# A change to a kernel

A Trainium2 kernel in raw Bass. Each change is traced through the code before it is run; then its result is given, and at the end why.

## The inputs

From the reference program:

~~~python
kernel_name = 'mk_prb_d2_jaxref_r4_85ad11'
~~~

The reference program's inputs, by name, type and shape:

~~~text
L0_attn_encodings: float32 [8, 1024, 256]
L0_attn_attn_W: float32 [256, 768]
L0_attn_attn_b: float32 [768]
L0_attn_out_W: float32 [256, 256]
L0_attn_out_b: float32 [256]
L0_ffn_router_w: float32 [256, 8]
L0_ffn_router_b: float32 [8]
L0_ffn_expert_w: float32 [8, 256, 256]
L0_ffn_expert_b: float32 [8, 256]
L1_attn_W1: float32 [512, 256]
L1_attn_b1: float32 [512]
L1_attn_W2: float32 [256, 512]
L1_attn_b2: float32 [256]
L1_attn_Wq: float32 [256, 256]
L1_attn_Wk: float32 [256, 256]
L1_attn_Wv: float32 [256, 256]
L1_attn_Wo: float32 [256, 256]
L1_ffn_W_exp: float32 [256, 1024]
L1_ffn_b_exp: float32 [1024]
L1_ffn_up_weights: float32 [10, 512, 2, 2]
L1_ffn_up_bias: float32 [1024]
L1_ffn_down_weights: float32 [10, 512, 2, 2]
L1_ffn_W_con: float32 [1024, 256]
L1_ffn_b_con: float32 [256]
L1_ffn_down_bias: float32 [256]
~~~

## The kernel

This version passes the check below. Parts that the changes do not touch are left out, as marked.

~~~python
from contextlib import ExitStack
import numpy as np
import concourse.bass as bass
from concourse import mybir
F32 = mybir.dt.float32
BF16 = mybir.dt.bfloat16
ALU = mybir.AluOpType
ACT = mybir.ActivationFunctionType
AX = mybir.AxisListType.X
P = 128
NB, T, D = 8, 1024, 256
H, HS = 16, 16
QH = 4
NQ = H // QH
TT = T // P
KC = D // P
NE = 8
FH = 1024
HT = FH // P
MH = 2 * D
MT = MH // P
STAGES = 10
HALF = 512
BLK = HS
Q_ORDER = (0, 0, 1, 0, 2, 1)
K_ORDER = (0, 1, 0, 2, 0, 1)
SROWS = BLK * len(Q_ORDER)
MROWS = 3
SCALE = HS ** -0.5
NEG = -1.0e30
BIG = 3.0e38
VC = HS + 1
LN_EPS = 1e-5
EPS = 1e-6
FIRST_AHEAD = 1.3
BUTTER_RATE = 0.15
class Counter:
    def __init__(self, sem):
        self.sem, self.n = sem, 0
    def add(self, by):
        self.n += by
        return self, self.n
class Lane:
    cost = 0.0
    def __init__(self, name, counter, price):
        self.name, self.counter, self.queue, self.known, self.price = name, counter, [], {}, price
    def wait(self, *marks):
        for m in marks:
            if m is None:
                continue
            counter, value = m
            if self.known.get(id(counter), 0) < value:
                self.known[id(counter)] = value
                self.queue.append(lambda eng, s=counter.sem, v=value: eng.wait_ge(s, v))
    def do(self, fn, *marks, done=None, by=1, signal=True, price=None):
        self.wait(*marks)
        Lane.cost += self.price if price is None else price
        if not signal:
            self.queue.append(lambda eng: fn(eng))
            return None
        counter = done or self.counter
        mark = counter.add(by)
        self.queue.append(lambda eng, s=counter.sem: fn(eng).then_inc(s, by))
        return mark
    def run(self, eng):
        for step in self.queue:
            step(eng)
class Memory:
    def __init__(self, nc, ctx):
        self.nc, self.ctx, self.held = nc, ctx, {}
    def get(self, name, make):
        if name not in self.held:
            self.held[name] = make()
        return self.held[name]
def two_layers(mem, a, out, plan):
    nc, ctx = mem.nc, mem.ctx
    def sb(name, shape, dt=F32):
        return mem.get(name, lambda: ctx.enter_context(nc.sbuf_tensor(name, shape, dt)))
    def bank(name):
        return mem.get(name, lambda: ctx.enter_context(nc.psum_tensor(name, [P, HALF], F32)))
    def sem(name):
        return Counter(mem.get(name, lambda: ctx.enter_context(nc.semaphore(name))))
# ... lines 83 to 86 left out
    sp = Lane("sp", None, 20)
    pe_scores, pe_max = sem("pe_scores"), sem("pe_max")
    act_exp, dve_max = sem("act_exp"), sem("dve_max")
    weights_in = sem("weights_in")
    def load(dst, src, counter, *marks):
        return sp.do(lambda e: e.dma_start(dst, src), *marks, done=counter, by=16)
    max_bank = [bank("max0"), bank("max1")]
    score_bank = [bank("score0"), bank("score1")]
    pv_bank = [bank("pv0"), bank("pv1")]
    chain_bank, bulk_bank = bank("chain"), bank("bulk")
    max_free, score_free, pv_free = [None, None], [None, None], [None, None]
    free = {"chain": None, "bulk": None}
    ident, ident_bf = sb("ident", [P, P]), sb("ident_bf", [P, P], BF16)
    causal = sb("causal", [P, P], BF16)
    ones_row = sb("ones_row", [1, P])
    power = sb("power", [P, 2, TT])
    w0qk, b0qk = sb("w0qk", [P, KC, NQ, P]), sb("b0qk", [P, NQ])
    w0v, b0v = sb("w0v", [P, KC, D]), sb("b0v", [P, D])
    w0o, b0o = sb("w0o", [P, KC, D]), sb("b0o", [1, D])
    rw, rb = sb("rw", [P, KC, NE]), sb("rb", [P, NE])
    expert_b = sb("expert_b", [NE, D])
    first_wins = sb("first_wins", [P, TT, NE])
    w1qk, w1v, w1o = sb("w1qk", [P, KC, NQ, P]), sb("w1v", [P, KC, D]), sb("w1o", [P, KC, D])
    wm1, bm1, wm1c = sb("wm1", [P, KC, MH]), sb("bm1", [P, MT]), sb("wm1c", [P, MT])
    wm2, bm2, eta = sb("wm2", [P, MT, 2, P]), sb("bm2", [P, 2]), sb("eta", [P, 2])
    wexp, bexp = sb("wexp", [P, KC, FH]), sb("bexp", [P, HT])
    upb = sb("upb", [P, HT])
    wcon = sb("wcon", [P, HT, D])
    bcon = sb("bcon", [1, D])
    w_expert = [sb(f"w_expert{i}", [P, KC, D]) for i in range(2)]
    qstack = [sb(f"qstack{i}", [P, QH, T], BF16) for i in range(3)]
    kstack = [sb(f"kstack{i}", [P, QH, T], BF16) for i in range(3)]
    values = [sb(f"values{i}", [P, TT, H, VC]) for i in range(2)]
    prob = [sb(f"prob{i}", [P, QH, HALF]) for i in range(2)]
    srcT = [sb(f"srcT{i}", [P, KC, T]) for i in range(2)]
    normT = sb("normT", [P, KC, T])
    acc = [sb(f"acc{i}", [P, TT, D]) for i in range(2)]
    tok = [sb(f"tok{i}", [P, TT, D]) for i in range(2)]
    part = [sb(f"part{i}", [P, T], BF16) for i in range(3)]
    rest, gated = sb("rest", [P, HALF]), sb("gated", [P, HALF])
    hid = sb("hid", [P, 4 * HALF])
    metric = sb("metric", [P, 2, T])
    turned = sb("turned", [P, HALF])
    maxes = [sb(f"maxes{i}", [P, 2, QH, TT]) for i in range(2)]
    negmax = sb("negmax", [P, QH * TT])
    mrest = sb("mrest", [QH * TT, P])
    mpart = [sb("mpart", [QH * TT, 3, P], BF16)] * 2
    stats, mv = sb("stats", [P, TT, 6]), sb("mv", [P, TT, 2])
    small = sb("small", [P, 12, TT])
    rstd = sb("rstd", [P, TT])
    recip = sb("recip", [P, 4, QH])
    logit = sb("logit", [P, TT, NE])
    lwork = sb("lwork", [P, TT, NE])
    lmax, lsum = sb("lmax", [P, TT]), sb("lsum", [P, TT])
    gate_w = [sb(f"gate_w{i}", [P, TT, NE]) for i in range(2)]
    gateT = sb("gateT", [NE, T])
    x1_dram = mem.get("x1", lambda: nc.dram_tensor("x1_scratch", [NB, P, TT, D], F32, kind="Internal").ap())
    bf_w = metric[:, :, :].rearrange("p a b -> p (a b)").rearrange("p (c j) -> p c j", c=4)
    bf_t = hid[:, :].rearrange("p (c j) -> p c j", c=4)
    bias_row, dbias = normT[0:1, 0, :], normT[0:1, 1, 0:D]
    def bcast(ap, n, p=P):
        return ap.rearrange("(o n) -> o n", o=1).to_broadcast((p, n))
    W = {}
    def weight(name, dst, src):
        W[name] = load(dst, src, weights_in)
# ... lines 152 to 179 left out
    all_weights = (weights_in, weights_in.n)
    zeroed = pool.do(lambda e: e.memset(ident[:], 0.0))
    id_ready = pool.do(lambda e: e.affine_select(out=ident[:], in_=ident[:], compare_op=ALU.not_equal,
                                                 fill=1.0, base=0, pattern=[[-1, P]],
                                                 channel_multiplier=1), zeroed)
# ... lines 185 to 195 left out
    consts.append(pool.do(lambda e: e.memset(power[:, 0, :], -0.5)))
    consts.append(pool.do(lambda e: e.memset(power[:, 1, :], 0.5)))
    for n in range(NE):
        consts.append(pool.do(lambda e, n=n: e.memset(first_wins[:, :, n:n + 1], float(NE - n))))
    consts.append(dve.do(lambda e: e.memset(eta[:], 1.0)))
    dve.do(lambda e: e.memset(eta[0:1, 0:1], -1.0), consts[-1])
    for i in range(2):
        consts.append(pool.do(lambda e, i=i: e.memset(values[i][:, :, :, HS:VC], 1.0)))
    for i in range(3):
        k_ones = dve.do(lambda e, i=i: e.memset(kstack[i][SROWS:SROWS + MROWS, :, :], 1.0))
    ready = consts[-1]
    for b in pv_bank:
        pv_clear = dve.do(lambda e, b=b: e.memset(b[:], 0.0))
    pv_free = [pv_clear, pv_clear]
    blocks = [(0, 0), (0, 1)]
    for b in range(NB - 2):
        blocks += [(1, b), (0, b + 2)]
    blocks += [(1, NB - 2), (1, NB - 1)]
    NBL = len(blocks)
    NP_ = NBL * NQ
    srcT_ready, values_ready, normT_ready, metric_ready = {}, {}, {}, {}
    srcT_read, values_read = [None, None], [None, None]
    normT_read = metric_read = hid_read = None
    tok_read, acc_ready = [None, None], {}
    stack_in, stackm_in = [sem(f"stack_in{i}") for i in range(3)], [sem(f"stackm_in{i}") for i in range(3)]
    stack_ready, stackm_ready, stack_read = {}, {}, [None, None, None]
    maxes_read = [None, None]
    state = {"parts_read": None, "rest_read": None, "gated_read": None, "turned_read": None,
             "mpart": None, "hid_read": None, "normT_read": None, "metric_read": [None, None],
             "x1": {}, "ffn": None, "experts": [None, None], "gateT_read": None,
             "gate_read": [None, None], "recip": None, "metric_hold": None}
    expert_in = [sem("expert_in0"), sem("expert_in1")]
    heads_out = {}
    def mm(bk, lhsT, rhs, start, stop, *marks, done=False, counter=None):
        n = 1
        for size in rhs.shape[1:]:
            n *= size
        return pe.do(lambda e: e.matmul(bk, lhsT, rhs, start=start, stop=stop), *marks,
                     signal=done, done=counter, price=n * (4 if rhs.dtype == F32 else 1) / 2.4)
    def small_op(lane, fn, *marks):
        return lane.do(fn, *marks)
    def transpose_block(src, src_ready, dst, dst_free):
        last = None
# ... lines 239 to 252 left out
    def norm_job(bi):
        layer, b = blocks[bi]
        buf = bi % 2
# ... lines 256 to 277 left out
        normT_ready[bi] = yield from transpose_block(y, xn, normT, (state["normT_read"],))
        turned_all = (pe.counter, pe.counter.n)
        S = lambda i: small[:, i, :]
# ... lines 281 to 324 left out
        layer, _ = blocks[bi]
        buf = bi % 2
# ... lines 327 to 344 left out
        values_ready[bi] = last
        srcT_read[buf] = m
    def router_job(bi):
        buf = bi % 2
        G = gate_w[buf]
# ... lines 350 to 364 left out
        ex = act.do(lambda e: e.activation(logit[:], lwork[:], ACT.Exp), sh)
        eq = dve.do(lambda e: e.tensor_scalar(lwork[:], lwork[:], 0.0, None, ALU.is_equal), ex)
        eq = dve.do(lambda e: e.tensor_tensor(lwork[:], lwork[:], first_wins[:], ALU.mult), eq, ready)
        fm = dve.do(lambda e: e.tensor_reduce(lmax[:], lwork[:], AX, ALU.max), eq)
        yield False
        oh = dve.do(lambda e: e.tensor_tensor(lwork[:], lwork[:], bc(lmax), ALU.is_equal), fm)
        sm = dve.do(lambda e: e.tensor_reduce(lsum[:], logit[:], AX, ALU.add), ex)
        sm = dve.do(lambda e: e.reciprocal(lsum[:], lsum[:]), sm)
        gw = dve.do(lambda e: e.tensor_tensor(G[:], lwork[:], bc(lsum), ALU.mult), oh, sm, state["gate_read"][buf])
        state["gate_ready", bi] = gw
        yield False
    def experts_job(bi, quarter):
        buf = bi % 2
        for ex in range(2 * quarter, 2 * quarter + 2):
            s = ex % 2
            win = load(w_expert[s][:], a["expert_w"][ex], expert_in[s], state["experts"][s])
            for t in range(0, TT, 2):
                for i in range(2):
                    for c in range(KC):
                        m = mm(bulk_bank[:, i * D:(i + 1) * D], srcT[buf][:, c, (t + i) * P:(t + i + 1) * P],
                               w_expert[s][:, c, :], c == 0, c == KC - 1, free["bulk"], win,
                               srcT_ready[bi], done=(i == 1 and c == KC - 1))
                        yield True
                state["experts"][s] = m
                for i in range(2):
                    key = ("moe", bi, t + i)
                    last = dve.do(lambda e, i=i, t=t, ex=ex: e.scalar_tensor_tensor(
                        out=acc[buf][:, t + i, :], in0=bulk_bank[:, i * D:(i + 1) * D],
                        scalar=gate_w[buf][:, t + i, ex:ex + 1], in1=acc[buf][:, t + i, :],
                        op0=ALU.mult, op1=ALU.add), m, state["gate_ready", bi], state.get(key))
                    state[key] = last
                free["bulk"] = last
                yield False
        srcT_read[buf] = m
        acc_ready[bi] = last
    def quad_job(n):
        bi, quad = divmod(n, NQ)
        layer, _ = blocks[bi]
        buf, slot = bi % 2, n % 3
        w = w0qk if layer == 0 else w1qk
        q0 = 0 if quad % 2 == 0 else 64
        k0 = 64 - q0
        for half in range(2):
            cols = slice(half * HALF, (half + 1) * HALF)
            for c in range(KC):
                m = mm(chain_bank[:], w[:, c, quad, :], srcT[buf][:, c, cols], c == 0, c == KC - 1,
                       free["chain"], srcT_ready[bi], all_weights, done=(c == KC - 1))
                yield True
            if layer == 0:
                bias = b0qk[:, quad:quad + 1]
                hi = act.do(lambda e, cols=cols, bias=bias: e.activation(
                    part[0][:, cols], chain_bank[:], ACT.Identity, bias=bias), m, state["parts_read"], all_weights)
                r = dve.do(lambda e, cols=cols, bias=bias: e.scalar_tensor_tensor(
                    out=rest[:], in0=chain_bank[:], scalar=bias, in1=part[0][:, cols],
                    op0=ALU.add, op1=ALU.subtract), hi, state["rest_read"])
                free["chain"] = r
            else:
                g = metric[q0:q0 + 64, quad // 2, cols]
                a1 = dve.do(lambda e, g=g: e.tensor_tensor(gated[q0:q0 + 64, :], chain_bank[q0:q0 + 64, :], g,
                                                           ALU.mult), m, metric_ready[bi, quad // 2], state["gated_read"])
                a2 = act.do(lambda e: e.copy(gated[k0:k0 + 64, :], chain_bank[k0:k0 + 64, :]), m, state["gated_read"])
                state["metric_read"][quad // 2] = a1
                pe.wait(a1)
                free["chain"] = a2
                hi = dve.do(lambda e, cols=cols: e.tensor_copy(part[0][:, cols], gated[:]), a1, a2, state["parts_read"])
                r = pool.do(lambda e, cols=cols: e.tensor_tensor(rest[:], gated[:], part[0][:, cols], ALU.subtract),
                            hi, state["rest_read"])
                state["gated_read"] = r
            mid = pool.do(lambda e, cols=cols: e.tensor_scalar(part[1][:, cols], rest[:], 1.0, 0.0, ALU.mult, ALU.add),
                          r, state["parts_read"])
            lo = pool.do(lambda e, cols=cols: e.tensor_tensor(part[2][:, cols], rest[:], part[1][:, cols], ALU.subtract),
                         mid, state["parts_read"])
            state["rest_read"] = lo
            yield False
        srcT_read[buf] = m
        for i, (pq, pk) in enumerate(zip(Q_ORDER, K_ORDER)):
            rows = slice(i * BLK, (i + 1) * BLK)
            load(qstack[slot][rows, :, :], part[pq][q0:q0 + 64, :], stack_in[slot], hi, lo, stack_read[slot])
            mark = load(kstack[slot][rows, :, :], part[pk][k0:k0 + 64, :], stack_in[slot])
        stack_ready[n] = mark
        state["parts_read"] = mark
        yield False
    def metric_job(bi):
        hidden = hid[:].rearrange("p (m n) -> p m n", m=MT)
        for half in range(2):
            cols = slice(half * HALF, (half + 1) * HALF)
            for mt in range(MT):
                for c in range(KC):
                    m = mm(bulk_bank[:], wm1[:, c, mt * P:(mt + 1) * P], normT[:, c, cols], c == 0, c == KC - 1,
                           free["bulk"], normT_ready[bi], all_weights, done=(c == KC - 1))
                    yield True
                th = act.do(lambda e, mt=mt: e.activation(hidden[:, mt, :], bulk_bank[:], ACT.Tanh,
                                                          bias=bm1[:, mt:mt + 1]), m, state["hid_read"], state["bm1_ready"])
                free["bulk"] = th
                yield False
            for pair in range(2):
                for kt in range(MT):
                    m = mm(bulk_bank[:], wm2[:, kt, pair, :], hidden[:, kt, :], kt == 0, kt == MT - 1,
                           free["bulk"], th, done=(kt == MT - 1))
                    yield True
                g = metric[:, pair, cols]
                t2 = act.do(lambda e, g=g, pair=pair: e.activation(g, bulk_bank[:], ACT.Tanh, bias=bm2[:, pair:pair + 1]),
                            m, state["metric_read"][pair], state["metric_hold"])
                free["bulk"] = t2
                metric_ready[bi, pair] = dve.do(lambda e, g=g, pair=pair: e.tensor_scalar(
                    g, g, 0.1, eta[:, pair:pair + 1], ALU.mult, ALU.add), t2, ready)
                yield False
            state["hid_read"] = m
        state["normT_read"] = m
    def ffn_job(bi, quarters):
        buf = bi % 2
        Q = T // 4
        hidden = hid[:].rearrange("p (h n) -> p h n", h=HT)
        for q in quarters:
            cols = slice(q * Q, (q + 1) * Q)
            for ht in range(0, HT, 2):
                for i in range(2):
                    for c in range(KC):
                        m = mm(bulk_bank[:, i * Q:(i + 1) * Q], wexp[:, c, (ht + i) * P:(ht + i + 1) * P],
                               normT[:, c, cols], c == 0, c == KC - 1, free["bulk"], normT_ready[bi],
                               state["ffn_ready"], state["ffn_ready2"], done=(i == 1 and c == KC - 1))
                        yield True
                ev = dve.do(lambda e, ht=ht: e.tensor_tensor(
                    hidden[:, ht:ht + 2, :], bulk_bank[:].rearrange("p (h n) -> p h n", h=2),
                    bexp[:, ht:ht + 2].rearrange("p (h o) -> p h o", o=1).to_broadcast((P, 2, Q)), ALU.add),
                    m, state["hid_read"], state["ffn_bias"])
                free["bulk"] = ev
                yield False
            state["normT_read"] = m
            ge = act.do(lambda e: e.activation(hid[:], hid[:], ACT.Gelu), ev)
            yield False
            for i in range(2):
                for ht in range(HT):
                    m = mm(bulk_bank[:, i * D:(i + 1) * D], hidden[:, ht, i * P:(i + 1) * P], wcon[:, ht, :],
                           ht == 0, False, free["bulk"], ge)
                    yield True
                m = mm(bulk_bank[:, i * D:(i + 1) * D], ones_row[:], bcon[:], False, True, state["bcon_ready"],
                       ready, done=(i == 1))
            state["hid_read"] = m
            yield True
            view = acc[buf][:, 2 * q:2 * q + 2, :]
            last = dve.do(lambda e, view=view: e.tensor_tensor(view, bulk_bank[:].rearrange("p (t d) -> p t d", t=2),
                                                               view, ALU.add), m, acc_loaded[bi])
            free["bulk"] = last
            yield False
        acc_ready[bi] = last
    butterfly_in, wcon_in = sem("butterfly_in"), sem("wcon_in")
    def butterfly_job():
        bw_in = butterfly_in
        temp = [None]
        done = all_weights
        wread = None
        for stage in range(STAGES):
# ... lines 518 to 525 left out
        for ht in range(HT):
# ... lines 527 to 532 left out
        state["bcon_ready"] = dve.do(lambda e: e.tensor_tensor(bcon[:], bcon[:], dbias, ALU.add), all_weights)
# ... lines 534 to 545 left out
        for ht in range(0, HT, 2):
# ... lines 547 to 550 left out
                        held[tile][:, (ht + i) * P:(ht + i + 1) * P], ident[:]), free["chain"], done_t, dn, id_ready,
# ... lines 552 to 561 left out
        yield False
    def butterfly_stage(p, y, s, order, win, ydone, wread):
        va, vb = y[:, :, 0, :], y[:, :, 1, :]
        sh = lambda v: v.rearrange("p (n s) -> p n s", s=s)
        for i, src in enumerate((va, vb, va, vb)):
            m = dve.do(lambda e, i=i, src=src: e.tensor_tensor(sh(bf_t[0:p, i, :]), src, sh(bf_w[0:p, order[i], :]),
                                                                ALU.mult), win, ydone, wread)
            if i % 2 == 1:
                yield False
        r = dve.do(lambda e: e.tensor_tensor(va, sh(bf_t[0:p, 0, :]), sh(bf_t[0:p, 1, :]), ALU.add), m)
        r = dve.do(lambda e: e.tensor_tensor(vb, sh(bf_t[0:p, 2, :]), sh(bf_t[0:p, 3, :]), ALU.add), m)
        yield False
        return r, r
    def load_job(bi):
        layer, b = blocks[bi]
        buf = bi % 2
        src = x_dram[b] if layer == 0 else x1_dram[b]
        acc_loaded[bi] = load(acc[buf][:], src, x_in[buf], state.get(("stored", buf)),
                              state["x1"].get(b) if layer == 1 else None)
        yield False
    def finish_job(bi):
        layer, b = blocks[bi]
        buf = bi % 2
        O = tok[buf]
        w = w0o if layer == 0 else w1o
        for half in range(2 if layer == 0 else 0):
            for i in range(4):
                m = pe.do(lambda e, i=i, t=half * 4 + i: e.transpose(
                    chain_bank[0:NE, i * P:(i + 1) * P], gate_w[buf][:, t, :], ident[:]),
                    free["chain"], state["gate_ready", bi], id_ready, signal=(i == 3))
            state["gate_read"][buf] = m
            yield True
            gates = dve.do(lambda e, half=half: e.tensor_copy(gateT[:, half * HALF:(half + 1) * HALF],
                                                              chain_bank[0:NE, :]), m, state["gateT_read"])
            free["chain"] = gates
            yield False
        for t in range(0, TT, 2):
            for i in range(4):
                m = pe.do(lambda e, i=i, t=t: e.transpose(
                    chain_bank[:, i * P:(i + 1) * P], O[:, t + i // 2, (i % 2) * P:(i % 2 + 1) * P], ident[:]),
                    free["chain"], heads_out[bi], signal=(i == 3))
            tok_read[buf] = m
            yield True
            ev = act.do(lambda e: e.copy(turned[:], chain_bank[:]), m, state["turned_read"])
            free["chain"] = ev
            yield True
            for i in range(2):
                for c in range(KC):
                    last = layer == 1 and c == KC - 1
                    m = mm(chain_bank[:, i * D:(i + 1) * D], turned[:, (2 * i + c) * P:(2 * i + c + 1) * P], w[:, c, :],
                           c == 0, last, ev, free["chain"], done=(last and i == 1))
                    yield True
                if layer == 0:
                    mm(chain_bank[:, i * D:(i + 1) * D], ones_row[:], b0o[:], False, False, ready)
                    m = mm(chain_bank[:, i * D:(i + 1) * D], gateT[:, (t + i) * P:(t + i + 1) * P], expert_b[:],
                           False, True, gates, done=(i == 1))
            state["turned_read"] = m
            yield True
            view = acc[buf][:, t:t + 2, :]
            pv = chain_bank[:].rearrange("p (t d) -> p t d", t=2)
            if layer == 0:
                last = dve.do(lambda e, view=view, pv=pv: e.tensor_tensor(view, pv, view, ALU.add), m, acc_ready[bi])
                free["chain"] = last
            else:
                g2 = gated[:].rearrange("p (t d) -> p t d", t=2)
                z = dve.do(lambda e: e.tensor_scalar(gated[:], chain_bank[:], 0.1, 8.0, ALU.mult, ALU.min), m, state["gated_read"])
                free["chain"] = z
                z = dve.do(lambda e: e.tensor_scalar(gated[:], gated[:], -8.0, None, ALU.max), z)
# ... lines 630 to 637 left out
                yield True
                last = dve.do(lambda e, view=view, g2=g2: e.tensor_tensor(view, g2, view, ALU.add), x0, acc_ready[bi])
                state["gated_read"] = last
            dst = x1_dram[b] if layer == 0 else out_dram[b]
            store = sp.do(lambda e, view=view, dst=dst, t=t: e.dma_start(dst[:, t:t + 2, :], view), last,
                          done=acc_out[buf], by=16)
            yield False
        if layer == 0:
            state["gateT_read"] = m
        state[("stored", buf)] = store
        if layer == 0:
            state["x1"][b] = store
    zsum = sb("zsum", [P, 2])
    def heads_job(n, hq, bank_i, pv_mark):
        bi, quad = divmod(n, NQ)
        O = tok[bi % 2]
        ev = act.do(lambda e: e.copy(turned[:], pv_bank[bank_i][:]), pv_mark, state["turned_read"])
        pv_free[bank_i] = ev
        for i in range(4):
            m = pe.do(lambda e, i=i: e.transpose(chain_bank[:, i * P:(i + 1) * P], turned[:, i * P:(i + 1) * P], ident[:]),
                      free["chain"], ev, signal=(i == 3))
        state["turned_read"] = m
        yield True
        bk = chain_bank[:].rearrange("p (t h r) -> p t h r", t=4, h=QH)
        rc = dve.do(lambda e: e.reciprocal(recip[:].rearrange("p t (h o) -> p t h o", o=1), bk[:, :, :, HS:HS + 1]),
                    m, state["recip"])
        dst = O[:, hq * 4:hq * 4 + 4, quad * 64:(quad + 1) * 64].rearrange("p t (h d) -> p t h d", h=QH)
        last = dve.do(lambda e: e.tensor_tensor(dst, bk[:, :, :, 0:HS], recip[:].rearrange(
            "p t (h o) -> p t h o", o=1).to_broadcast((P, 4, QH, HS)), ALU.mult), rc, tok_read[bi % 2])
        state["recip"] = last
        free["chain"] = last
        heads_out[bi] = last
        yield False
    def maxes_job(n):
        slot, mb = n % 3, n % 2
        M = maxes[mb]
# ... lines 674 to 691 left out
    def first_pass(n):
        bi, _ = divmod(n, NQ)
        layer, _ = blocks[bi]
        slot, M = n % 3, maxes[n % 2]
        pe.wait(k_ones)
        if layer == 0:
            dve.do(lambda e: e.memset(M[:, 1, :, 0:4], BIG), maxes_read[n % 2], done=dve_max)
        for j in range(QH):
            for t in range(TT):
                for half in range(2):
# ... lines 702 to 713 left out
                    if diag:
                        m = mm(bk[:, width - P:width], ident_bf[:], causal[:], False, True, causal_ready,
                               done=True, counter=pe_max)
                    max_free[i] = dve.do(lambda e, bk=bk, width=width, half=half, j=j, t=t: e.tensor_reduce(
                        M[:, half, j, t:t + 1], bk[:, 0:width], AX, ALU.max, negate=True), m, maxes_read[n % 2],
                        done=dve_max)
                    yield
    first_pass.count = 0
    def second_pass(n):
        bi, quad = divmod(n, NQ)
        layer, _ = blocks[bi]
        slot, V = n % 3, values[bi % 2]
        pending = None
        def product(hq, kt, nk, c0, pb, masked):
            for j in range(QH):
                m = pe.do(lambda e, j=j: e.matmul(pv_bank[hq][32 * j:32 * j + VC, c0:HALF], V[:, kt, 4 * quad + j, :],
                                                  prob[pb][:, j, c0:HALF], start=(kt == 0), stop=(kt == nk - 1)),
                          masked, values_ready[bi], pv_free[hq] if kt == 0 else None, signal=(j == QH - 1), price=180)
            second_pass.read[pb] = m
            return m
        for hq in range(2):
            nk = TT if layer == 1 or hq == 1 else 4
            for kt in range(nk):
                c0 = max(0, kt * P - hq * HALF) if layer == 0 else 0
                pb = second_pass.count % 2
                second_pass.count += 1
                for j in range(QH):
                    i = j % 2
                    m = mm(score_bank[i][:, c0:HALF], kstack[slot][0:SROWS + MROWS, j, kt * P:(kt + 1) * P],
                           qstack[slot][0:SROWS + MROWS, j, hq * HALF + c0:(hq + 1) * HALF], True, True,
                           score_free[i], stack_ready[n], stackm_ready[n], done=True, counter=pe_scores)
                    e_ = act.do(lambda e, i=i, j=j, c0=c0, pb=pb: e.activation(prob[pb][:, j, c0:HALF],
                                score_bank[i][:, c0:HALF], ACT.Exp, scale=SCALE), m, second_pass.read[pb], done=act_exp)
                    score_free[i] = e_
                    if j == 1 and pending:
                        product(*pending)
                        pending = None
                        yield None
                    if j < QH - 1:
                        yield None
                masked = e_
                if layer == 0 and kt * P >= hq * HALF:
                    view = prob[pb][:, :, c0:c0 + P]
                    masked = pool.do(lambda e, view=view: e.affine_select(
                        out=view, in_=view, compare_op=ALU.is_ge, fill=0.0, base=0,
                        pattern=[[0, QH], [1, P]], channel_multiplier=-1), e_)
                pending = (hq, kt, nk, c0, pb, masked)
                if kt == nk - 1:
                    stack_read[slot] = (pe_scores, pe_scores.n)
                yield None
                if kt == nk - 1:
                    m = product(*pending)
                    pending = None
                    values_read[bi % 2] = m
                    yield ("out", n, hq, m)
    second_pass.count, second_pass.read = 0, [None, None]
    class Stream:
        def __init__(self):
            self.jobs, self.urgent, self.held, self.now = [], [], False, None
        def step(self):
            if self.now is None or (not self.held and self.urgent and not self.now[1]):
                if self.urgent:
                    if self.now is not None:
                        self.jobs.insert(0, self.now[0])
                    self.now = (self.urgent.pop(0), True)
                elif self.jobs:
                    self.now = (self.jobs.pop(0), False)
# ... lines 781 to 787 left out
        def empty(self):
            return self.now is None and not self.jobs and not self.urgent
        def drain(self):
            while not self.empty():
                self.step()
    chain, bulk = Stream(), Stream()
    butter_credit = [0.0]
    def jobs_of(period):
        bi, q = divmod(period, NQ)
        cj, bj = [], []
        if q == 0 and bi >= 1:
            cj.append(finish_job(bi - 1))
            if bi + 1 < NBL:
                cj.append(load_job(bi + 1))
        if period + 2 < NP_:
            cj.append(quad_job(period + 2))
        nb = bi + 1
        two_in_a_row = nb < NBL and blocks[bi][0] == 1 and blocks[nb][0] == 1
        if q == two_in_a_row and nb < NBL:
            cj.append(norm_job(nb))
        if q == 1 and nb < NBL:
            cj.append(values_job(nb))
            if blocks[nb][0] == 0:
                cj.append(router_job(nb))
        if q in (2, 3) and nb < NBL:
            bj.append(ffn_job(nb, (q - 2,)) if blocks[nb][0] == 1 else experts_job(nb, q - 2))
        if q == 0:
            bj.append(ffn_job(bi, (2, 3) if two_in_a_row else (2,)) if blocks[bi][0] == 1 else experts_job(bi, 2))
        if q == 1 and not two_in_a_row:
            bj.append(ffn_job(bi, (3,)) if blocks[bi][0] == 1 else experts_job(bi, 3))
        if q == 1 and nb < NBL and blocks[nb][0] == 1 and not two_in_a_row:
            bj.append(metric_job(nb))
        return cj, bj, two_in_a_row
    def run_all(*jobs):
        for g in jobs:
            for _ in g:
                pass
# ... lines 825 to 829 left out
    for period in range(NP_):
        bi, q = divmod(period, NQ)
        cj, bj, two_in_a_row = jobs_of(period)
        chain.jobs += cj
        bulk.jobs += bj
        atten = second_pass(period)
        first = first_pass(period + 1) if period + 1 < NP_ else iter(())
        def step_second():
            ev = next(atten, "end")
            if ev == "end":
                return False
            if ev is not None:
                chain.urgent.append(heads_job(ev[1], ev[2], ev[2], ev[3]))
            return True
        def step_first():
            if next(first, "end") == "end":
                if period + 1 < NP_:
                    chain.urgent.append(maxes_job(period + 1))
                return False
            return True
        def step_butterfly():
            if not butter or chain.held:
                return bool(butter)
            held = next(butter[0], "end")
            while held is True:
                held = next(butter[0], "end")
            if held == "end":
                butter.clear()
                return False
            return True
# ... lines 860 to 863 left out
            def progress(s):
                return work[s] / (plan.get((period, s), 1.0) * 1.0 + 1e-9) / ahead[s]
# ... lines 866 to 880 left out
        chain.drain()
        bulk.drain()
        if period == NQ - 1 and butter:
            while chain.held:
                chain.step()
            run_all(butter.pop())
        if q == 1 and two_in_a_row:
            run_all(metric_job(bi + 1))
    run_all(finish_job(NBL - 1))
    for c in acc_out:
        sp.wait((c, c.n))
    return did, (sp, pe, act, dve, pool)
def build(nc, aps, out):
    with ExitStack() as ctx:
        mem = Memory(nc, ctx)
        plan, _ = two_layers(mem, aps, out, {})
        plan, _ = two_layers(mem, aps, out, plan)
        _, (sp, pe, act, dve, pool) = two_layers(mem, aps, out, plan)
        with nc.Block() as block:
            block.sync(sp.run)
            block.tensor(pe.run)
            block.scalar(act.run)
            block.vector(dve.run)
            block.gpsimd(pool.run)
def kernel(**inputs):
# ... lines 906 to 908 left out
    def rows(w):
        return w.reshape(w.shape[0] // P, P, -1).transpose(1, 0, 2)
    def quad_cols(w):
        w = w.reshape(*w.shape[:-1], NQ, QH, HS)
        return np.swapaxes(w, -1, -2).reshape(*w.shape[:-3], NQ, QH * HS)
    def qk_cols(q, k):
        q, k = quad_cols(q), quad_cols(k)
        even = np.concatenate([q, k], -1)
        odd = np.concatenate([k, q], -1)
        pick = [even[..., i, :] if i % 2 == 0 else odd[..., i, :] for i in range(NQ)]
        return np.stack(pick, -2)
# ... lines 920 to 955 left out
    for name, v in host.items():
        v = np.ascontiguousarray(v)
        arrays["in_" + name] = v
        aps[name] = nc.dram_tensor("in_" + name, v.shape, mybir.dt.from_np(v.dtype), kind="ExternalInput").ap()
    out = nc.dram_tensor("out", (NB, T, D), F32, kind="ExternalOutput").ap()
# ... lines 961 to 964 left out
~~~

## The check

Each version is built for the chip and then run in the instruction-level simulator with its race detector on. The run must end, and the outputs must be finite and agree with the reference within bounds. A version can fail by a data race, a semaphore race, a deadlock, NaN or inf, wrong values, a read of memory that it has not written, or a refusal by the build. The simulator fills memory that was never written with NaN and refuses most reads of bytes that still belong to an earlier tile.

## Change 1, to the kernel above

~~~diff
--- before.py
+++ after.py
@@ -33,7 +33,7 @@
 LN_EPS = 1e-5
 EPS = 1e-6
 FIRST_AHEAD = 1.3
-BUTTER_RATE = 0.15
+BUTTER_RATE = 0.25
 class Counter:
     def __init__(self, sem):
         self.sem, self.n = sem, 0
@@ -92,10 +92,11 @@
         return sp.do(lambda e: e.dma_start(dst, src), *marks, done=counter, by=16)
     max_bank = [bank("max0"), bank("max1")]
     score_bank = [bank("score0"), bank("score1")]
-    pv_bank = [bank("pv0"), bank("pv1")]
-    chain_bank, bulk_bank = bank("chain"), bank("bulk")
-    max_free, score_free, pv_free = [None, None], [None, None], [None, None]
-    free = {"chain": None, "bulk": None}
+    pv_bank = bank("pv")
+    chain_bank = bank("chain")
+    bulk_banks = [bank("bulk0"), bank("bulk1")]
+    max_free, score_free = [None, None], [None, None]
+    free = {"chain": None, 0: None, 1: None, "pv": None}
     ident, ident_bf = sb("ident", [P, P]), sb("ident_bf", [P, P], BF16)
     causal = sb("causal", [P, P], BF16)
     ones_row = sb("ones_row", [1, P])
@@ -126,7 +127,7 @@
     rest, gated = sb("rest", [P, HALF]), sb("gated", [P, HALF])
     hid = sb("hid", [P, 4 * HALF])
     metric = sb("metric", [P, 2, T])
-    turned = sb("turned", [P, HALF])
+    turned, headsT = sb("turned", [P, HALF]), sb("headsT", [P, HALF])
     maxes = [sb(f"maxes{i}", [P, 2, QH, TT]) for i in range(2)]
     negmax = sb("negmax", [P, QH * TT])
     mrest = sb("mrest", [QH * TT, P])
@@ -139,7 +140,7 @@
     lwork = sb("lwork", [P, TT, NE])
     lmax, lsum = sb("lmax", [P, TT]), sb("lsum", [P, TT])
     gate_w = [sb(f"gate_w{i}", [P, TT, NE]) for i in range(2)]
-    gateT = sb("gateT", [NE, T])
+    gateT = sb("gateT", [NE, HALF])
     x1_dram = mem.get("x1", lambda: nc.dram_tensor("x1_scratch", [NB, P, TT, D], F32, kind="Internal").ap())
     bf_w = metric[:, :, :].rearrange("p a b -> p (a b)").rearrange("p (c j) -> p c j", c=4)
     bf_t = hid[:, :].rearrange("p (c j) -> p c j", c=4)
@@ -204,9 +205,7 @@
     for i in range(3):
         k_ones = dve.do(lambda e, i=i: e.memset(kstack[i][SROWS:SROWS + MROWS, :, :], 1.0))
     ready = consts[-1]
-    for b in pv_bank:
-        pv_clear = dve.do(lambda e, b=b: e.memset(b[:], 0.0))
-    pv_free = [pv_clear, pv_clear]
+    free["pv"] = dve.do(lambda e: e.memset(pv_bank[:], 0.0))
     blocks = [(0, 0), (0, 1)]
     for b in range(NB - 2):
         blocks += [(1, b), (0, b + 2)]
@@ -373,27 +372,31 @@
         gw = dve.do(lambda e: e.tensor_tensor(G[:], lwork[:], bc(lsum), ALU.mult), oh, sm, state["gate_read"][buf])
         state["gate_ready", bi] = gw
         yield False
+    def next_bulk():
+        state["bulk"] = i = 1 - state.get("bulk", 1)
+        return i, bulk_banks[i]
     def experts_job(bi, quarter):
         buf = bi % 2
         for ex in range(2 * quarter, 2 * quarter + 2):
             s = ex % 2
             win = load(w_expert[s][:], a["expert_w"][ex], expert_in[s], state["experts"][s])
             for t in range(0, TT, 2):
+                bk_i, bulk = next_bulk()
                 for i in range(2):
                     for c in range(KC):
-                        m = mm(bulk_bank[:, i * D:(i + 1) * D], srcT[buf][:, c, (t + i) * P:(t + i + 1) * P],
-                               w_expert[s][:, c, :], c == 0, c == KC - 1, free["bulk"], win,
+                        m = mm(bulk[:, i * D:(i + 1) * D], srcT[buf][:, c, (t + i) * P:(t + i + 1) * P],
+                               w_expert[s][:, c, :], c == 0, c == KC - 1, free[bk_i], win,
                                srcT_ready[bi], done=(i == 1 and c == KC - 1))
                         yield True
                 state["experts"][s] = m
                 for i in range(2):
                     key = ("moe", bi, t + i)
-                    last = dve.do(lambda e, i=i, t=t, ex=ex: e.scalar_tensor_tensor(
-                        out=acc[buf][:, t + i, :], in0=bulk_bank[:, i * D:(i + 1) * D],
+                    last = dve.do(lambda e, i=i, t=t, ex=ex, bulk=bulk: e.scalar_tensor_tensor(
+                        out=acc[buf][:, t + i, :], in0=bulk[:, i * D:(i + 1) * D],
                         scalar=gate_w[buf][:, t + i, ex:ex + 1], in1=acc[buf][:, t + i, :],
                         op0=ALU.mult, op1=ALU.add), m, state["gate_ready", bi], state.get(key))
                     state[key] = last
-                free["bulk"] = last
+                free[bk_i] = last
                 yield False
         srcT_read[buf] = m
         acc_ready[bi] = last
@@ -449,23 +452,25 @@
         for half in range(2):
             cols = slice(half * HALF, (half + 1) * HALF)
             for mt in range(MT):
+                bk_i, bulk = next_bulk()
                 for c in range(KC):
-                    m = mm(bulk_bank[:], wm1[:, c, mt * P:(mt + 1) * P], normT[:, c, cols], c == 0, c == KC - 1,
-                           free["bulk"], normT_ready[bi], all_weights, done=(c == KC - 1))
+                    m = mm(bulk[:], wm1[:, c, mt * P:(mt + 1) * P], normT[:, c, cols], c == 0, c == KC - 1,
+                           free[bk_i], normT_ready[bi], all_weights, done=(c == KC - 1))
                     yield True
-                th = act.do(lambda e, mt=mt: e.activation(hidden[:, mt, :], bulk_bank[:], ACT.Tanh,
+                th = act.do(lambda e, mt=mt, bulk=bulk: e.activation(hidden[:, mt, :], bulk[:], ACT.Tanh,
                                                           bias=bm1[:, mt:mt + 1]), m, state["hid_read"], state["bm1_ready"])
-                free["bulk"] = th
+                free[bk_i] = th
                 yield False
             for pair in range(2):
+                bk_i, bulk = next_bulk()
                 for kt in range(MT):
-                    m = mm(bulk_bank[:], wm2[:, kt, pair, :], hidden[:, kt, :], kt == 0, kt == MT - 1,
-                           free["bulk"], th, done=(kt == MT - 1))
+                    m = mm(bulk[:], wm2[:, kt, pair, :], hidden[:, kt, :], kt == 0, kt == MT - 1,
+                           free[bk_i], th, done=(kt == MT - 1))
                     yield True
                 g = metric[:, pair, cols]
-                t2 = act.do(lambda e, g=g, pair=pair: e.activation(g, bulk_bank[:], ACT.Tanh, bias=bm2[:, pair:pair + 1]),
+                t2 = act.do(lambda e, g=g, pair=pair, bulk=bulk: e.activation(g, bulk[:], ACT.Tanh, bias=bm2[:, pair:pair + 1]),
                             m, state["metric_read"][pair], state["metric_hold"])
-                free["bulk"] = t2
+                free[bk_i] = t2
                 metric_ready[bi, pair] = dve.do(lambda e, g=g, pair=pair: e.tensor_scalar(
                     g, g, 0.1, eta[:, pair:pair + 1], ALU.mult, ALU.add), t2, ready)
                 yield False
@@ -478,34 +483,36 @@
         for q in quarters:
             cols = slice(q * Q, (q + 1) * Q)
             for ht in range(0, HT, 2):
+                bk_i, bulk = next_bulk()
                 for i in range(2):
                     for c in range(KC):
-                        m = mm(bulk_bank[:, i * Q:(i + 1) * Q], wexp[:, c, (ht + i) * P:(ht + i + 1) * P],
-                               normT[:, c, cols], c == 0, c == KC - 1, free["bulk"], normT_ready[bi],
+                        m = mm(bulk[:, i * Q:(i + 1) * Q], wexp[:, c, (ht + i) * P:(ht + i + 1) * P],
+                               normT[:, c, cols], c == 0, c == KC - 1, free[bk_i], normT_ready[bi],
                                state["ffn_ready"], state["ffn_ready2"], done=(i == 1 and c == KC - 1))
                         yield True
-                ev = dve.do(lambda e, ht=ht: e.tensor_tensor(
-                    hidden[:, ht:ht + 2, :], bulk_bank[:].rearrange("p (h n) -> p h n", h=2),
+                ev = dve.do(lambda e, ht=ht, bulk=bulk: e.tensor_tensor(
+                    hidden[:, ht:ht + 2, :], bulk[:].rearrange("p (h n) -> p h n", h=2),
                     bexp[:, ht:ht + 2].rearrange("p (h o) -> p h o", o=1).to_broadcast((P, 2, Q)), ALU.add),
                     m, state["hid_read"], state["ffn_bias"])
-                free["bulk"] = ev
+                free[bk_i] = ev
                 yield False
             state["normT_read"] = m
             ge = act.do(lambda e: e.activation(hid[:], hid[:], ACT.Gelu), ev)
             yield False
+            bk_i, bulk = next_bulk()
             for i in range(2):
                 for ht in range(HT):
-                    m = mm(bulk_bank[:, i * D:(i + 1) * D], hidden[:, ht, i * P:(i + 1) * P], wcon[:, ht, :],
-                           ht == 0, False, free["bulk"], ge)
+                    m = mm(bulk[:, i * D:(i + 1) * D], hidden[:, ht, i * P:(i + 1) * P], wcon[:, ht, :],
+                           ht == 0, False, free[bk_i], ge)
                     yield True
-                m = mm(bulk_bank[:, i * D:(i + 1) * D], ones_row[:], bcon[:], False, True, state["bcon_ready"],
+                m = mm(bulk[:, i * D:(i + 1) * D], ones_row[:], bcon[:], False, True, state["bcon_ready"],
                        ready, done=(i == 1))
             state["hid_read"] = m
             yield True
             view = acc[buf][:, 2 * q:2 * q + 2, :]
-            last = dve.do(lambda e, view=view: e.tensor_tensor(view, bulk_bank[:].rearrange("p (t d) -> p t d", t=2),
+            last = dve.do(lambda e, view=view, bulk=bulk: e.tensor_tensor(view, bulk[:].rearrange("p (t d) -> p t d", t=2),
                                                                view, ALU.add), m, acc_loaded[bi])
-            free["bulk"] = last
+            free[bk_i] = last
             yield False
         acc_ready[bi] = last
     butterfly_in, wcon_in = sem("butterfly_in"), sem("wcon_in")
@@ -584,18 +591,17 @@
         buf = bi % 2
         O = tok[buf]
         w = w0o if layer == 0 else w1o
-        for half in range(2 if layer == 0 else 0):
-            for i in range(4):
-                m = pe.do(lambda e, i=i, t=half * 4 + i: e.transpose(
-                    chain_bank[0:NE, i * P:(i + 1) * P], gate_w[buf][:, t, :], ident[:]),
-                    free["chain"], state["gate_ready", bi], id_ready, signal=(i == 3))
-            state["gate_read"][buf] = m
-            yield True
-            gates = dve.do(lambda e, half=half: e.tensor_copy(gateT[:, half * HALF:(half + 1) * HALF],
-                                                              chain_bank[0:NE, :]), m, state["gateT_read"])
-            free["chain"] = gates
-            yield False
         for t in range(0, TT, 2):
+            if layer == 0 and t % 4 == 0:
+                for i in range(4):
+                    m = pe.do(lambda e, i=i, t=t: e.transpose(
+                        chain_bank[0:NE, i * P:(i + 1) * P], gate_w[buf][:, t + i, :], ident[:]),
+                        free["chain"], state["gate_ready", bi], id_ready, signal=(i == 3))
+                state["gate_read"][buf] = m
+                yield True
+                gates = dve.do(lambda e: e.tensor_copy(gateT[:], chain_bank[0:NE, :]), m, state["gateT_read"])
+                free["chain"] = gates
+                yield False
             for i in range(4):
                 m = pe.do(lambda e, i=i, t=t: e.transpose(
                     chain_bank[:, i * P:(i + 1) * P], O[:, t + i // 2, (i % 2) * P:(i % 2 + 1) * P], ident[:]),
@@ -613,9 +619,11 @@
                     yield True
                 if layer == 0:
                     mm(chain_bank[:, i * D:(i + 1) * D], ones_row[:], b0o[:], False, False, ready)
-                    m = mm(chain_bank[:, i * D:(i + 1) * D], gateT[:, (t + i) * P:(t + i + 1) * P], expert_b[:],
+                    m = mm(chain_bank[:, i * D:(i + 1) * D], gateT[:, (t % 4 + i) * P:(t % 4 + i + 1) * P], expert_b[:],
                            False, True, gates, done=(i == 1))
             state["turned_read"] = m
+            if layer == 0:
+                state["gateT_read"] = m
             yield True
             view = acc[buf][:, t:t + 2, :]
             pv = chain_bank[:].rearrange("p (t d) -> p t d", t=2)
@@ -642,21 +650,17 @@
             store = sp.do(lambda e, view=view, dst=dst, t=t: e.dma_start(dst[:, t:t + 2, :], view), last,
                           done=acc_out[buf], by=16)
             yield False
-        if layer == 0:
-            state["gateT_read"] = m
         state[("stored", buf)] = store
         if layer == 0:
             state["x1"][b] = store
     zsum = sb("zsum", [P, 2])
-    def heads_job(n, hq, bank_i, pv_mark):
+    def heads_job(n, hq):
         bi, quad = divmod(n, NQ)
         O = tok[bi % 2]
-        ev = act.do(lambda e: e.copy(turned[:], pv_bank[bank_i][:]), pv_mark, state["turned_read"])
-        pv_free[bank_i] = ev
         for i in range(4):
-            m = pe.do(lambda e, i=i: e.transpose(chain_bank[:, i * P:(i + 1) * P], turned[:, i * P:(i + 1) * P], ident[:]),
-                      free["chain"], ev, signal=(i == 3))
-        state["turned_read"] = m
+            m = pe.do(lambda e, i=i: e.transpose(chain_bank[:, i * P:(i + 1) * P], headsT[:, i * P:(i + 1) * P], ident[:]),
+                      free["chain"], state["headsT"], signal=(i == 3))
+        state["headsT_read"] = m
         yield True
         bk = chain_bank[:].rearrange("p (t h r) -> p t h r", t=4, h=QH)
         rc = dve.do(lambda e: e.reciprocal(recip[:].rearrange("p t (h o) -> p t h o", o=1), bk[:, :, :, HS:HS + 1]),
@@ -722,15 +726,7 @@
     def second_pass(n):
         bi, quad = divmod(n, NQ)
         layer, _ = blocks[bi]
-        slot, V = n % 3, values[bi % 2]
-        pending = None
-        def product(hq, kt, nk, c0, pb, masked):
-            for j in range(QH):
-                m = pe.do(lambda e, j=j: e.matmul(pv_bank[hq][32 * j:32 * j + VC, c0:HALF], V[:, kt, 4 * quad + j, :],
-                                                  prob[pb][:, j, c0:HALF], start=(kt == 0), stop=(kt == nk - 1)),
-                          masked, values_ready[bi], pv_free[hq] if kt == 0 else None, signal=(j == QH - 1), price=180)
-            second_pass.read[pb] = m
-            return m
+        slot = n % 3
         for hq in range(2):
             nk = TT if layer == 1 or hq == 1 else 4
             for kt in range(nk):
@@ -745,11 +741,10 @@
                     e_ = act.do(lambda e, i=i, j=j, c0=c0, pb=pb: e.activation(prob[pb][:, j, c0:HALF],
                                 score_bank[i][:, c0:HALF], ACT.Exp, scale=SCALE), m, second_pass.read[pb], done=act_exp)
                     score_free[i] = e_
-                    if j == 1 and pending:
-                        product(*pending)
-                        pending = None
+                    if j == 2 and second_pass.pending:
                         yield None
-                    if j < QH - 1:
+                        yield product(*second_pass.pending)
+                    elif j < QH - 1:
                         yield None
                 masked = e_
                 if layer == 0 and kt * P >= hq * HALF:
@@ -757,16 +752,23 @@
                     masked = pool.do(lambda e, view=view: e.affine_select(
                         out=view, in_=view, compare_op=ALU.is_ge, fill=0.0, base=0,
                         pattern=[[0, QH], [1, P]], channel_multiplier=-1), e_)
-                pending = (hq, kt, nk, c0, pb, masked)
-                if kt == nk - 1:
-                    stack_read[slot] = (pe_scores, pe_scores.n)
+                second_pass.pending = (n, hq, kt, nk, c0, pb, masked)
                 yield None
-                if kt == nk - 1:
-                    m = product(*pending)
-                    pending = None
-                    values_read[bi % 2] = m
-                    yield ("out", n, hq, m)
-    second_pass.count, second_pass.read = 0, [None, None]
+        stack_read[slot] = (pe_scores, pe_scores.n)
+    def product(n, hq, kt, nk, c0, pb, masked):
+        bi, quad = divmod(n, NQ)
+        V = values[bi % 2]
+        for j in range(QH):
+            m = pe.do(lambda e, j=j: e.matmul(pv_bank[32 * j:32 * j + VC, c0:HALF], V[:, kt, QH * quad + j, :],
+                                              prob[pb][:, j, c0:HALF], start=(kt == 0), stop=(kt == nk - 1)),
+                      masked, values_ready[bi], free["pv"] if kt == 0 else None, signal=(j == QH - 1), price=180)
+        second_pass.read[pb] = values_read[bi % 2] = m
+        second_pass.pending = None
+        if kt < nk - 1:
+            return None
+        state["headsT"] = free["pv"] = act.do(lambda e: e.copy(headsT[:], pv_bank[:]), m, state.get("headsT_read"))
+        return n, hq
+    second_pass.count, second_pass.read, second_pass.pending = 0, [None, None], None
     class Stream:
         def __init__(self):
             self.jobs, self.urgent, self.held, self.now = [], [], False, None
@@ -795,10 +797,6 @@
     def jobs_of(period):
         bi, q = divmod(period, NQ)
         cj, bj = [], []
-        if q == 0 and bi >= 1:
-            cj.append(finish_job(bi - 1))
-            if bi + 1 < NBL:
-                cj.append(load_job(bi + 1))
         if period + 2 < NP_:
             cj.append(quad_job(period + 2))
         nb = bi + 1
@@ -839,7 +837,12 @@
             if ev == "end":
                 return False
             if ev is not None:
-                chain.urgent.append(heads_job(ev[1], ev[2], ev[2], ev[3]))
+                chain.urgent.append(heads_job(*ev))
+                n, hq = ev
+                if hq == 1 and n % NQ == NQ - 1:
+                    chain.jobs.insert(0, finish_job(n // NQ))
+                    if n // NQ + 2 < NBL:
+                        chain.jobs.insert(1, load_job(n // NQ + 2))
             return True
         def step_first():
             if next(first, "end") == "end":
@@ -886,7 +889,7 @@
             run_all(butter.pop())
         if q == 1 and two_in_a_row:
             run_all(metric_job(bi + 1))
-    run_all(finish_job(NBL - 1))
+    run_all(heads_job(*product(*second_pass.pending)), finish_job(NBL - 1))
     for c in acc_out:
         sp.wait((c, c.n))
     return did, (sp, pe, act, dve, pool)
~~~

### Trace

1. Hunks in order.
- `BUTTER_RATE` goes from 0.15 to 0.25.
- `pv0`, `pv1` and `bulk` become `pv`, `bulk0` and `bulk1`; `free` gets the keys 0, 1 and "pv".
- New SBUF tile `headsT` [P, HALF]; `gateT` shrinks to [NE, HALF].
- One memset clears the single pv bank.
- `next_bulk` rotates the bulk bank in `experts_job`, `metric_job` and `ffn_job`.
- `finish_job` transposes gates every four tiles, indexes `gateT` with `t % 4 + i`, and sets `gateT_read` at each pair.
- `heads_job` reads `headsT`; the PSUM copy moves into `product`.
- `second_pass` keeps `pending` across halves and periods; `product` becomes a shared function.
- `finish_job` and `load_job` are queued from `step_second`; the tail runs the last product.

2. Space. PSUM banks are max 2, score 2, pv 1, chain 1 and bulk 2, which is 8, each [P, 512] fp32 = 2 KiB. The Trainium skill gives 8 banks of 2 KiB per partition, so it fits. SBUF gains 2048 bytes for `headsT` and loses 2048 for `gateT`, since the row length sets the reservation. Net zero.

3. Bulk rotation. `state["bulk"] = i = 1 - state.get("bulk", 1)` gives 0, 1, 0, and so on. Experts trip t=0 uses bank 0 and sets `free[0] = last`; t=2 uses bank 1; t=4 waits `free[0]`. Each lambda binds `bulk=bulk`, so no late binding reaches another bank. The final group of an ffn quarter calls `next_bulk()` after the Gelu and waits `free[bk_i]` and `ge`. In `metric_job`, `th` is the last of four ACT marks on one in-order counter, so it covers all four slices of `hidden`. Each bank has its own reader mark, and the `hid` waits remain. Closed by `free[bk_i] = last`, `th`, `t2` and `ev`.

4. gateT. At t=0, tiles 0..3 fill columns 0..511; t=0 reads 0,1 and t=2 reads 2,3. At t=4 tiles 4..7 overwrite. Does the overwrite wait for the readers? The copy waits `state["gateT_read"]`, set after the done matmul of t=2, and PE finishes matmuls in order. `router_job` runs at q == 1 of the next period set, after `gate_read` has been set by the finish at q == 0. Closed.

5. Product pipeline. Very first trip: pending is None, so j=0..2 take `elif` and yield. At kt=0 end, pending=(0,0,0,4,0,pb 0,masked). At kt=1, j=2, product kt=0 is issued and `read[0]` set. At kt=2 the exp into prob[0] waits `read[0]`. Middle: hq=0's last kt=3 (pb 1) is issued during hq=1 kt=0 (pb 0). That second one needs `read[0]` from kt=2, issued during kt=3. Across a period the count continues in the same way. Good.

6. Single pv bank. The kt=0 product waits `free["pv"]`, the ACT copy of the previous accumulation; that copy waits `m`, the signalled j=3 matmul. Four j groups sit at partitions 32j, one quadrant each; the Trainium skill makes clearing per bank and quadrant, so the four starts do not disturb one another. c0 is 0 at kt=0, so the full width is started. Rows 17..31 were zeroed by the memset. No overlap in the bank is left.

7. Deadlock. Every mark is made by an earlier `do`, so every wait points to an instruction emitted before; emission order is an order in which all can finish. No cycle.

8. Removed waits: the `turned` waits in `heads_job` go with its use of `turned`; `finish_job` still guards it with `turned_read`. `stack_read[slot]` is now set after the last yield, when the generator is resumed to its end; `quad_job` for that slot is made in the next period. `values_read` is set in each product; the last product of block bi-1 comes early in q == 0 of bi, and `values_job` runs at q == 1. Fine, provided the main loop (partly left out) runs the generator out.

9. Queueing of finish. In period 4 the out event comes at the fourth step of `second_pass`. `heads_job` goes to urgent, and finish and load to the head of jobs. Could `norm_job(nb)` start before the load? It stands behind `quad_job`, which has seven steps, four of them costly fp32 matmuls (512*4/2.4 = 853 each), so four cheap attention steps should not see it exhausted. If quad is pre-empted it is reinserted ahead of finish; norm stays behind load. The urgent heads precede finish, so `heads_out[bi]` is the last quad's.

10. headsT overwrite. The copy in `product` waits `state.get("headsT_read")`, a mark set only when `heads_job` is emitted. Can a second final product be emitted before the first heads job? Then both jobs would read the second half's data, with marks satisfied: finite wrong values. Between outs there are at least four kt trips of attention (layer 0, hq=0), about 20 steps. In that span the chain stream must leave its held section (`quad_job` holds for one half: two matmul steps and the evacuation) and take urgent. `chain.drain()` at the period's end closes the hq=0 job. For hq=1's job it depends on the scheduling loop and its balance.

11. Estimating that balance. In layer 0 the next final product falls at about 4.75 of 12 kt trips, 36 to 40 percent of the attention work. In a q of 2 or 3 the chain holds one quad, two heads jobs and a maxes job; half a quad is about a third of that, by guessed lane prices. The heads job then comes just before the limit. The loop (lines 860 to 880) and lane prices are left out, so this stays a thin margin and not a shown failure. Layer 1 has eight trips per half and is safe.

12. Tail. `product(*second_pass.pending)` is evaluated first and returns (NP_-1, 1), as kt == nk-1; the generators then run in order. The earlier heads job was drained. Finish uses `acc_ready[NBL-1]`, set by drained bulk work. Sound.

13. Butterfly rate. It only moves issue earlier; the printed marks and the forced run at `period == NQ - 1` still bound it. Its body is partly left out.

14. Weighing. Banks, bulk rotation, gates and pending close on printed lines. The riskiest new access is the ACT copy into `headsT`: `headsT_read` guards it only if the heads job has been emitted, which urgent priority and the balanced loop make likely. A pass is the forecast, with wrong values as the alternative.

Verdict before the run: it passes the check (chance of passing: 70 in 100).

### Result

The version passed the check.

## Why change 1 passed

A near version was refused by the build:

~~~text
AssertionError: ran out of SBUF while allocating tensor gateT (dt.float32[8, 1024]); need 4096B, have 2112B (base=227232, top=229344)
  line 143, in two_layers: gateT = sb("gateT", [NE, T])
  line 78, in sb: return mem.get(name, lambda: ctx.enter_context(nc.sbuf_tensor(name, shape, dt)))
  line 73, in get: self.held[name] = make()
  line 78, in <lambda>: return mem.get(name, lambda: ctx.enter_context(nc.sbuf_tensor(name, shape, dt)))
~~~

From that version to this one:

~~~diff
--- before.py
+++ after.py
@@ -141,5 +141,5 @@
     lmax, lsum = sb("lmax", [P, TT]), sb("lsum", [P, TT])
     gate_w = [sb(f"gate_w{i}", [P, TT, NE]) for i in range(2)]
-    gateT = sb("gateT", [NE, T])
+    gateT = sb("gateT", [NE, HALF])
     x1_dram = mem.get("x1", lambda: nc.dram_tensor("x1_scratch", [NB, P, TT, D], F32, kind="Internal").ap())
     bf_w = metric[:, :, :].rearrange("p a b -> p (a b)").rearrange("p (c j) -> p c j", c=4)
@@ -592,16 +592,15 @@
         O = tok[buf]
         w = w0o if layer == 0 else w1o
-        for half in range(2 if layer == 0 else 0):
-            for i in range(4):
-                m = pe.do(lambda e, i=i, t=half * 4 + i: e.transpose(
-                    chain_bank[0:NE, i * P:(i + 1) * P], gate_w[buf][:, t, :], ident[:]),
-                    free["chain"], state["gate_ready", bi], id_ready, signal=(i == 3))
-            state["gate_read"][buf] = m
-            yield True
-            gates = dve.do(lambda e, half=half: e.tensor_copy(gateT[:, half * HALF:(half + 1) * HALF],
-                                                              chain_bank[0:NE, :]), m, state["gateT_read"])
-            free["chain"] = gates
-            yield False
         for t in range(0, TT, 2):
+            if layer == 0 and t % 4 == 0:
+                for i in range(4):
+                    m = pe.do(lambda e, i=i, t=t: e.transpose(
+                        chain_bank[0:NE, i * P:(i + 1) * P], gate_w[buf][:, t + i, :], ident[:]),
+                        free["chain"], state["gate_ready", bi], id_ready, signal=(i == 3))
+                state["gate_read"][buf] = m
+                yield True
+                gates = dve.do(lambda e: e.tensor_copy(gateT[:], chain_bank[0:NE, :]), m, state["gateT_read"])
+                free["chain"] = gates
+                yield False
             for i in range(4):
                 m = pe.do(lambda e, i=i, t=t: e.transpose(
@@ -621,7 +620,9 @@
                 if layer == 0:
                     mm(chain_bank[:, i * D:(i + 1) * D], ones_row[:], b0o[:], False, False, ready)
-                    m = mm(chain_bank[:, i * D:(i + 1) * D], gateT[:, (t + i) * P:(t + i + 1) * P], expert_b[:],
+                    m = mm(chain_bank[:, i * D:(i + 1) * D], gateT[:, (t % 4 + i) * P:(t % 4 + i + 1) * P], expert_b[:],
                            False, True, gates, done=(i == 1))
             state["turned_read"] = m
+            if layer == 0:
+                state["gateT_read"] = m
             yield True
             view = acc[buf][:, t:t + 2, :]
@@ -650,6 +651,4 @@
                           done=acc_out[buf], by=16)
             yield False
-        if layer == 0:
-            state["gateT_read"] = m
         state[("stored", buf)] = store
         if layer == 0:
~~~

The place where the near version failed is SBUF. The change adds `headsT = sb("headsT", [P, HALF])`, 512 × 4 = 2048 bytes per partition. The line that pays for it is `gateT = sb("gateT", [NE, HALF])`, which drops from 4096 to 2048.

The near version had `headsT` but kept `gateT` at `[NE, T]`. Its message reads "need 4096B, have 2112B": 229344 − 227232 = 2112. The 8-row tile is charged its full row length, as the message shows. Now 2112 − 2048 = 64 bytes remain, and the later `zsum` row takes 8. The kernel before had 2112 + 2048 − 4096 = 64 left as well. The message's top, 229344, lies 32 bytes below 224 KiB, not at the roughly 208 KiB the Trainium skill calls usable.

Halving the tile is sound only because the gate transposes move into the loop at `t % 4 == 0`. Tiles t to t+3 fill 512 columns, and the reads use `(t % 4 + i) * P`, so the last slice ends at 512. `state["gateT_read"] = m` after each pair names the matmul of t=2 for the copy at t=4. The copy also waits the mark of the t=4 transposes, a later value of the same in-order PE counter, so `Lane.wait` adds no second wait there. By the code, setting it only at the end, as before, would still have left that overwrite ordered (not run).

The trace in hindsight. Step 2 decided it: 2048 bytes gained, 2048 lost, net zero, with the correct reason that row length sets the reservation. It formed no total, but none was needed, since the earlier kernel built with the same sum. Step 4 closed the reuse of the halved tile. Recounted: banks 2+2+1+1+2 = 8, 20 steps in four trips, 4.75/12 ≈ 40 percent, 853 per matmul.

Steps 10 and 11 left open whether a second copy into `headsT` could be emitted before the first heads job; the result settles that for this schedule in the simulator. Step 11 rested on guessed prices and the left-out scheduling loop, step 9 on an estimate of it, and step 13 on the partly unseen butterfly body.

To carry over. When a change adds an on-chip buffer to a nearly full SBUF and pays by shrinking another, sum the row bytes of both whatever their partition count. Then check that the shrunken tile's indices and its read mark follow the new reuse interval.
